# Gram and turn hand-over order within each block of the DLRM tower's static schedule

A Trainium2 kernel in raw Bass, reviewed for correctness before it was run.

## The reference

~~~python
import numpy as np
import jax
import jax.numpy as jnp
def _softmax(x, axis=-1):
    return jax.nn.softmax(x, axis=axis)
def _gelu(x):
    return jax.nn.gelu(x, approximate=True)
def _silu(x):
    return jax.nn.silu(x)
def _sigmoid(x):
    return jax.nn.sigmoid(x)
def _layernorm(x, axis=-1, eps=1e-05):
    m = jnp.mean(x, axis=axis, keepdims=True)
    v = jnp.var(x, axis=axis, keepdims=True)
    return (x - m) / jnp.sqrt(v + eps)
def _scatter_add(tgt, idx, src, axis=0):
    return tgt.at[idx].add(src)
def _segment_sum(src, seg, n):
    return jax.ops.segment_sum(src, seg, n)
kernel_name = 'mk_dlrm_tower_d1_rec_r8_f79c23'
def setup_inputs(seed: int=0):
    np.random.seed(seed)
    _w = jnp.asarray
    def _rec_inputs():
        import jax
        import jax.numpy as jnp
        _tk = jax.random.key(seed)
        ids = jnp.stack([jax.random.randint(jax.random.fold_in(_tk, 200 + f), (2048,), 0, v, jnp.int32) for f, v in enumerate([1000, 12500, 1000, 125000, 1250, 1000, 12500, 12500, 1000, 1250, 1250, 1000, 1000, 1250, 12500, 1000, 12500, 1000, 12500, 12500, 1000, 1000, 1250, 1000, 1250, 1000])], axis=1)
        tbl_0 = 0.05 * jax.random.normal(jax.random.fold_in(_tk, 500 + 0), (1000, 128), jnp.float32)
        tbl_1 = 0.05 * jax.random.normal(jax.random.fold_in(_tk, 500 + 1), (12500, 128), jnp.float32)
        tbl_2 = 0.05 * jax.random.normal(jax.random.fold_in(_tk, 500 + 2), (1000, 128), jnp.float32)
        tbl_3 = 0.05 * jax.random.normal(jax.random.fold_in(_tk, 500 + 3), (125000, 128), jnp.float32)
        tbl_4 = 0.05 * jax.random.normal(jax.random.fold_in(_tk, 500 + 4), (1250, 128), jnp.float32)
        tbl_5 = 0.05 * jax.random.normal(jax.random.fold_in(_tk, 500 + 5), (1000, 128), jnp.float32)
        tbl_6 = 0.05 * jax.random.normal(jax.random.fold_in(_tk, 500 + 6), (12500, 128), jnp.float32)
        tbl_7 = 0.05 * jax.random.normal(jax.random.fold_in(_tk, 500 + 7), (12500, 128), jnp.float32)
        tbl_8 = 0.05 * jax.random.normal(jax.random.fold_in(_tk, 500 + 8), (1000, 128), jnp.float32)
        tbl_9 = 0.05 * jax.random.normal(jax.random.fold_in(_tk, 500 + 9), (1250, 128), jnp.float32)
        tbl_10 = 0.05 * jax.random.normal(jax.random.fold_in(_tk, 500 + 10), (1250, 128), jnp.float32)
        tbl_11 = 0.05 * jax.random.normal(jax.random.fold_in(_tk, 500 + 11), (1000, 128), jnp.float32)
        tbl_12 = 0.05 * jax.random.normal(jax.random.fold_in(_tk, 500 + 12), (1000, 128), jnp.float32)
        tbl_13 = 0.05 * jax.random.normal(jax.random.fold_in(_tk, 500 + 13), (1250, 128), jnp.float32)
        tbl_14 = 0.05 * jax.random.normal(jax.random.fold_in(_tk, 500 + 14), (12500, 128), jnp.float32)
        tbl_15 = 0.05 * jax.random.normal(jax.random.fold_in(_tk, 500 + 15), (1000, 128), jnp.float32)
        tbl_16 = 0.05 * jax.random.normal(jax.random.fold_in(_tk, 500 + 16), (12500, 128), jnp.float32)
        tbl_17 = 0.05 * jax.random.normal(jax.random.fold_in(_tk, 500 + 17), (1000, 128), jnp.float32)
        tbl_18 = 0.05 * jax.random.normal(jax.random.fold_in(_tk, 500 + 18), (12500, 128), jnp.float32)
        tbl_19 = 0.05 * jax.random.normal(jax.random.fold_in(_tk, 500 + 19), (12500, 128), jnp.float32)
        tbl_20 = 0.05 * jax.random.normal(jax.random.fold_in(_tk, 500 + 20), (1000, 128), jnp.float32)
        tbl_21 = 0.05 * jax.random.normal(jax.random.fold_in(_tk, 500 + 21), (1000, 128), jnp.float32)
        tbl_22 = 0.05 * jax.random.normal(jax.random.fold_in(_tk, 500 + 22), (1250, 128), jnp.float32)
        tbl_23 = 0.05 * jax.random.normal(jax.random.fold_in(_tk, 500 + 23), (1000, 128), jnp.float32)
        tbl_24 = 0.05 * jax.random.normal(jax.random.fold_in(_tk, 500 + 24), (1250, 128), jnp.float32)
        tbl_25 = 0.05 * jax.random.normal(jax.random.fold_in(_tk, 500 + 25), (1000, 128), jnp.float32)
        _rk = jax.random.fold_in(_tk, 7)
        r_dense_features = -0.000520686 + 1.00062 * jax.random.normal(jax.random.fold_in(_rk, 101), (2048, 128), jnp.float32)
        W_top1 = 0.0405887 * jax.random.normal(jax.random.fold_in(_tk, 801), (607, 512), jnp.float32)
        W_top2 = 0.0441942 * jax.random.normal(jax.random.fold_in(_tk, 802), (512, 256), jnp.float32)
        W_top3 = 0.0625 * jax.random.normal(jax.random.fold_in(_tk, 803), (256, 1), jnp.float32)
        b_top1 = jnp.zeros((512,), jnp.float32)
        b_top2 = jnp.zeros((256,), jnp.float32)
        return (r_dense_features, ids, tbl_0, tbl_1, tbl_2, tbl_3, tbl_4, tbl_5, tbl_6, tbl_7, tbl_8, tbl_9, tbl_10, tbl_11, tbl_12, tbl_13, tbl_14, tbl_15, tbl_16, tbl_17, tbl_18, tbl_19, tbl_20, tbl_21, tbl_22, tbl_23, tbl_24, tbl_25, W_top1, b_top1, W_top2, b_top2, W_top3)
    r_dense_features, ids, tbl_0, tbl_1, tbl_2, tbl_3, tbl_4, tbl_5, tbl_6, tbl_7, tbl_8, tbl_9, tbl_10, tbl_11, tbl_12, tbl_13, tbl_14, tbl_15, tbl_16, tbl_17, tbl_18, tbl_19, tbl_20, tbl_21, tbl_22, tbl_23, tbl_24, tbl_25, W_top1, b_top1, W_top2, b_top2, W_top3 = _rec_inputs()
    def _L0_rec_setup():
        import jax, jax.numpy as jnp
        import numpy as np
        NUM_SPARSE = 26
        EMBED_DIM = 128
        BATCH = 2048
        key = jax.random.key(seed)
        k1, k2 = jax.random.split(key)
        dense_features = jax.random.normal(k1, (BATCH, EMBED_DIM), dtype=jnp.float32)
        sparse_features = jax.random.normal(k2, (BATCH, NUM_SPARSE, EMBED_DIM), dtype=jnp.float32)
        return {'dense_features': dense_features, 'sparse_features': sparse_features}
    _L0_rec_all = _L0_rec_setup()
    _L0_rec_in = {k: v for k, v in _L0_rec_all.items() if k in ()}
    del _L0_rec_all
    return {'r_dense_features': r_dense_features, 'ids': ids, 'tbl_0': tbl_0, 'tbl_1': tbl_1, 'tbl_2': tbl_2, 'tbl_3': tbl_3, 'tbl_4': tbl_4, 'tbl_5': tbl_5, 'tbl_6': tbl_6, 'tbl_7': tbl_7, 'tbl_8': tbl_8, 'tbl_9': tbl_9, 'tbl_10': tbl_10, 'tbl_11': tbl_11, 'tbl_12': tbl_12, 'tbl_13': tbl_13, 'tbl_14': tbl_14, 'tbl_15': tbl_15, 'tbl_16': tbl_16, 'tbl_17': tbl_17, 'tbl_18': tbl_18, 'tbl_19': tbl_19, 'tbl_20': tbl_20, 'tbl_21': tbl_21, 'tbl_22': tbl_22, 'tbl_23': tbl_23, 'tbl_24': tbl_24, 'tbl_25': tbl_25, 'W_top1': W_top1, 'b_top1': b_top1, 'W_top2': W_top2, 'b_top2': b_top2, 'W_top3': W_top3}
def reference(r_dense_features, ids, tbl_0, tbl_1, tbl_2, tbl_3, tbl_4, tbl_5, tbl_6, tbl_7, tbl_8, tbl_9, tbl_10, tbl_11, tbl_12, tbl_13, tbl_14, tbl_15, tbl_16, tbl_17, tbl_18, tbl_19, tbl_20, tbl_21, tbl_22, tbl_23, tbl_24, tbl_25, W_top1, b_top1, W_top2, b_top2, W_top3):
    import jax
    import jax.numpy as jnp
    def _L0_rec_ref(dense_features, sparse_features):
        import jax, jax.numpy as jnp
        import numpy as np
        NUM_SPARSE = 26
        EMBED_DIM = 128
        BATCH = 2048
        F = NUM_SPARSE + 1
        combined = jnp.concatenate([dense_features[:, None, :], sparse_features], axis=1)
        interactions = jnp.einsum('bfd,bgd->bfg', combined, combined)
        iu, ju = jnp.triu_indices(F, k=1)
        interactions_flat = interactions[:, iu, ju]
        return jnp.concatenate([dense_features, interactions_flat], axis=1)
    e = jnp.stack([tbl_0[ids[:, 0]], tbl_1[ids[:, 1]], tbl_2[ids[:, 2]], tbl_3[ids[:, 3]], tbl_4[ids[:, 4]], tbl_5[ids[:, 5]], tbl_6[ids[:, 6]], tbl_7[ids[:, 7]], tbl_8[ids[:, 8]], tbl_9[ids[:, 9]], tbl_10[ids[:, 10]], tbl_11[ids[:, 11]], tbl_12[ids[:, 12]], tbl_13[ids[:, 13]], tbl_14[ids[:, 14]], tbl_15[ids[:, 15]], tbl_16[ids[:, 16]], tbl_17[ids[:, 17]], tbl_18[ids[:, 18]], tbl_19[ids[:, 19]], tbl_20[ids[:, 20]], tbl_21[ids[:, 21]], tbl_22[ids[:, 22]], tbl_23[ids[:, 23]], tbl_24[ids[:, 24]], tbl_25[ids[:, 25]]], axis=1)
    z = _L0_rec_ref(r_dense_features, e)
    z = z.reshape(z.shape[0], -1)
    h = jnp.concatenate([z, r_dense_features], axis=1)
    h = jnp.maximum(h @ W_top1 + b_top1, 0.0)
    h = jnp.maximum(h @ W_top2 + b_top2, 0.0)
    y = h @ W_top3
    return y
_drawn_inputs = setup_inputs
def setup_inputs(seed=0):
    import zlib
    import numpy as np
    out = dict(_drawn_inputs(seed))
    spreads = {'b_top1': (0.0, 0.1), 'b_top2': (0.0, 0.1)}
    factors = {}
    for name, (base, spread) in spreads.items():
        noise = np.random.default_rng([zlib.crc32(name.encode()), seed]).standard_normal(out[name].shape)
        drawn = base * np.exp(spread * noise) if base else spread * noise
        out[name] = jnp.asarray(drawn.astype(out[name].dtype))
    for name, factor in factors.items():
        out[name] = (out[name] * factor).astype(out[name].dtype)
    return out
~~~

## The kernel before

This version deadlocked:

~~~text
DeadlockException: Deadlock detected!
simulate(): machine quiescent with 55 timeline(s) still parked — deadlock:
  core 0 I-117: parked on SemWait { wait: SyncWait { sync_type: semaphore, id: 142, ant_name: Some("hot_ready"), wait_mode: sem_ge_imm, wait_value: Some(96), wait_reg: None }, receive_overhead_ns: 0 }
  core 0 I-1655: parked on DeviceAcquire { device: Engine { engine: PE, component: WAIT_STAGE }, role: OTHER, parts: DeviceParts { mask: 65535, mode: 0 } }
  core 0 I-1655: parked on SemWait { wait: SyncWait { sync_type: semaphore, id: 143, ant_name: Some("turn_done"), wait_mode: sem_ge_imm, wait_value: Some(1), wait_reg: None }, receive_overhead_ns: 29 }
  core 0 I-1656: parked on DeviceAcquire { device: Engine { engine: PE, component: WAIT_STAGE }, role: OTHER, parts: DeviceParts { mask: 65535, mode: 0 } }
  core 0 I-1657: parked on DeviceAcquire { device: Engine { engine: PE, component: WAIT_STAGE }, role: OTHER, parts: DeviceParts { mask: 65535, mode: 0 } }
  core 0 I-1658: parked on DeviceAcquire { device: Engine { engine: PE, component: WAIT_STAGE }, role: OTHER, parts: DeviceParts { mask: 65535, mode: 0 } }
  core 0 I-1659: parked on DeviceAcquire { device: Engine { engine: PE, component: WAIT_STAGE }, role: OTHER, parts: DeviceParts { mask: 65535, mode: 0 } }
  core 0 I-1660: parked on DeviceAcquire { device: Engine { engine: PE, component: WAIT_STAGE }, role: OTHER, parts: DeviceParts { mask: 65535, mode: 0 } }
[cut]
~~~

~~~python
import numpy as np
import concourse.bass as bass
from concourse import mybir
from contextlib import ExitStack
BATCH, DIM, TABLES = 2048, 128, 26
VOCAB = [1000, 12500, 1000, 125000, 1250, 1000, 12500, 12500, 1000, 1250, 1250, 1000, 1000, 1250,
         12500, 1000, 12500, 1000, 12500, 12500, 1000, 1000, 1250, 1000, 1250, 1000]
FEATURES = TABLES + 1
PAIRS = FEATURES * (FEATURES - 1) // 2
HIDDEN1, HIDDEN2 = 512, 256
BLOCK_LOOKUPS = [11] * 4
LOOKUPS, FEWEST = max(BLOCK_LOOKUPS), min(BLOCK_LOOKUPS)
LOOKED_UP = [t for t in range(TABLES) if VOCAB[t] == 1000][:LOOKUPS]
ORDER = [t + 1 for t in LOOKED_UP] + [t + 1 for t in range(TABLES) if t not in LOOKED_UP] + [0]
GATHERED = [f - 1 for f in ORDER[FEWEST:-1]]
SIDE = FEATURES - 1
BAND = 5
BLOCK = 512
def pair_list():
    pairs = []
    for r0 in range(0, SIDE - 1, BAND):
        pairs += [(r, s) for r in range(r0, r0 + BAND) for s in range(r0 + BAND - 1, SIDE)]
    pairs.append((SIDE - 1, SIDE - 1))
    for i in range(BAND - 1):
        pairs += [(r0 + i, s) for r0 in range(0, SIDE - 1, BAND) for s in range(r0 + i, r0 + BAND - 1)]
    return pairs
def pair_rows():
    rows = []
    for r, s in pair_list():
        a, b = sorted((ORDER[r], ORDER[s + 1]))
        rows.append(DIM + a * FEATURES - a * (a + 1) // 2 + (b - a - 1))
    assert len(set(rows)) == PAIRS
    return rows
def dlrm_tower(nc, dense, ids_gathered, ids_looked_up, tables, w1_dense, w1_pairs, b1, w2, b2, w3, out):
    fp32, fp32r = mybir.dt.float32, mybir.dt.float32r
    i32, i16, u32 = mybir.dt.int32, mybir.dt.int16, mybir.dt.uint32
    ALU, ACT = mybir.AluOpType, mybir.ActivationFunctionType
    TILE = 128
    TILES = BATCH // TILE
    BLOCKS = BATCH // BLOCK
    IN_BLOCK = BLOCK // TILE
    UNITS = [(t, 2) for t in range(0, TILES, 2)]
    def grouped(features):
        n = -(-len(features) // 4)
        return [features[len(features) * e // n:len(features) * (e + 1) // n] for e in range(n)]
    GROUP = [grouped(list(range(BLOCK_LOOKUPS[t // IN_BLOCK], FEATURES))) for t in range(TILES)]
    GROUP_USES = [(t, e) for t in range(TILES) for e in range(len(GROUP[t]))]
    GROUP_NO = {use: n for n, use in enumerate(GROUP_USES)}
    ROW_SLOTS = 5
    WARM_UP = 22
    CHUNKS = 8
    HALF = 16
    KCH = [128, 128, PAIRS - 256, DIM]
    N1, N2 = HIDDEN1 // 128, HIDDEN2 // 128
    HOTS = 6
    LIDS = 2
    LOOKS = [(b, i) for b in range(BLOCKS) for i in range(BLOCK_LOOKUPS[b])]
    timed = []
    def at(time, *step):
        timed.append((time, len(timed), step))
    FIRST, LENGTH, GROUP_TIME = 90.0, 84.0, 5.0
    def begins(b):
        return 3.0 if b == 0 else 3.0 + FIRST + LENGTH * (b - 1)
    def ends(b):
        return begins(b) + (FIRST if b == 0 else LENGTH)
    def look_time(k, h):
        b, i = LOOKS[k]
        if b == 0:
            return 9.0 + 4.5 * (i + h / 2)
        return begins(b) + 0.6 + 6.4 * (i + h / 2)
    def embed_time(t, e):
        g = GROUP_NO[t, e] - GROUP_NO[t // IN_BLOCK * IN_BLOCK, 0]
        return begins(t // IN_BLOCK) + GROUP_TIME * (g + 1) + 2.9
    for i in range(LOOKUPS):
        at(-20 + i, "load", i)
        at(-8 + 0.1 * i if i < 2 else look_time(i - 2, 1) - 0.1, "high", i)
        at(-7 + 0.1 * i if i < 2 else look_time(i - 2, 1) + 0.1, "low", i)
    at(-5, "weights_load")
    for k in range(len(LOOKS)):
        at(look_time(k - LIDS, 1) + 2.0 if k >= LIDS else -30 + k, "lids", k)
        at(look_time(k - 1, 1) + 0.02 if k else -6.5, "hots", k, 0)
        at(look_time(k, 0) + 0.02 if k else -6.4, "hots", k, 1)
        for h in range(2):
            at(look_time(k, h), "look", k, h)
        at(look_time(k, 1) + 0.01, "look_out", k)
    for t in range(TILES):
        for e in range(len(GROUP[t])):
            at(embed_time(t, e), "embed", t, e)
        before = GROUP_NO[t, len(GROUP[t]) - 1] - ROW_SLOTS
        at(embed_time(*GROUP_USES[before]) + 0.1 if before >= 0 else -3, "drow", t)
    for b in range(BLOCKS):
        first = b * IN_BLOCK
        last_rows = embed_time(first + IN_BLOCK - 1, len(GROUP[first]) - 1)
        at(last_rows - 4.6, "gram", first)
        at(last_rows - 2.8, "gram", first + 1)
        at(last_rows - 0.4, "gram", first + 2)
        at(last_rows + 0.4, "gram", first + 3)
        for q in range(IN_BLOCK):
            at(last_rows + 1.0 + 0.1 * q, "turn", first + q)
        at(last_rows + 1.15, "pairs", first)
        at(last_rows + 1.25, "pairs", first + 1)
        after = ends(b)
        at(after + 2.0, "pairs", first + 2)
        at(after + 2.1, "pairs", first + 3)
        u = first // 2
        if b < BLOCKS - 1:
            plan = [(0.3, 5.0, 2.5, 19.0, 3.0, 27.0), (29.0, 33.0, 3.0, 47.0, 3.0, 55.0)]
        else:
            plan = [(0.3, 2.5, 1.5, 10.0, 1.5, 13.0), (4.2, 13.5, 1.5, 20.0, 1.5, 24.0)]
        for v, (z_at, l1_at, l1_step, l2_at, l2_step, l3_at) in enumerate(plan):
            for c in range(2):
                at(after + z_at + 0.1 * c, "z", u + v, c)
            for n in range(N1):
                at(after + l1_at + l1_step * n, "l1", u + v, n)
            for n in range(N2):
                at(after + l2_at + l2_step * n, "l2", u + v, n)
            at(after + l3_at, "l3", u + v)
    for j in range(6):
        at(58 + 2 * j, "weights", j)
    STEPS = [step for _, _, step in sorted(timed)]
    STEP_NO = {step: i for i, step in enumerate(STEPS)}
    emb_bank_of, emb_before = {}, {}
    last_step, through = [None] * 3, [-3, -2, -1]
    for now, s in enumerate(STEPS):
        if s[0] == "embed" or (s[0] == "look" and s[2] == 0):
            i = through.index(min(through))
            emb_bank_of[s], emb_before[s] = i, last_step[i]
            last_step[i] = s
            through[i] = now if s[0] == "embed" else STEP_NO["look_out", s[1]]
    placed = {s: i + 1 for i, s in enumerate(s for s in STEPS if s[0] in ("embed", "look_out"))}
    mlp_uses = [s for s in STEPS if s[0] in ("z", "l1", "l2", "l3")]
    mlp_use = {s: i for i, s in enumerate(mlp_uses)}
    for u in range(2, len(UNITS)):
        for t in (2 * u, 2 * u + 1):
            assert STEP_NO["l1", u - 2, N1 - 1] < STEP_NO["embed", t, len(GROUP[t]) - 1]
    ctx = ExitStack()
    with ctx:
        def sb(name, shape, dt=fp32):
            return ctx.enter_context(nc.sbuf_tensor(name, shape, dt))
        def sem(name):
            return ctx.enter_context(nc.semaphore(name))
        def banks(name, n, width=1):
            return [ctx.enter_context(nc.psum_tensor(f"{name}{i}", [128, 512 * width], fp32)) for i in range(n)]
        ident = sb("ident", [128, 128])
        emb = sb("emb", [128, BLOCK, FEATURES])
        room_at = nc.sbuf_base
        room = sb("room", [128, 2 * (N1 + 3) * 2 * TILE])
        UNIT = 2 * TILE
        h1h = nc.alloc_sbuf_tensor_at("h1h", [128, N1, UNIT], fp32r, offset=room_at)
        h1l = nc.alloc_sbuf_tensor_at("h1l", [128, N1, UNIT], fp32r, offset=room_at + N1 * UNIT * 4)
        zh_at = room_at + 2 * N1 * UNIT * 4
        zh = nc.alloc_sbuf_tensor_at("zh", [128, 3, UNIT], fp32r, offset=zh_at)
        zl = nc.alloc_sbuf_tensor_at("zl", [128, 3, UNIT], fp32r, offset=zh_at + 3 * UNIT * 4)
        h2 = nc.alloc_sbuf_tensor_at("h2", [128, N2, UNIT], fp32, offset=zh_at)
        w1_stage = nc.alloc_sbuf_tensor_at("w1_stage", [128, 5, HIDDEN1], fp32, offset=room_at)
        w2_stage = nc.alloc_sbuf_tensor_at("w2_stage", [128, N1, HIDDEN2], fp32, offset=room_at + 5 * HIDDEN1 * 4)
        table_at = nc.sbuf_base
        table_hl = sb("table_hl", [128, LOOKUPS, 2, CHUNKS * DIM], fp32r)
        raw = nc.alloc_sbuf_tensor_at("raw", [128, LOOKUPS, 2, CHUNKS * DIM], fp32, offset=table_at)
        rows = sb("rows", [128, ROW_SLOTS, 4, DIM])
        hot = sb("hot", [128, HOTS, BLOCK], fp32r)
        lids = sb("lids", [128, LIDS, BLOCK], i16)
        dense_h = sb("dense_h", [128, 2, UNIT], fp32r)
        dense_l = sb("dense_l", [128, 2, UNIT], fp32r)
        w1h = sb("w1h", [128, 4, HIDDEN1], fp32r)
        w1l = sb("w1l", [128, 4, HIDDEN1], fp32r)
        w2h = sb("w2h", [128, N1, HIDDEN2], fp32r)
        w2l = sb("w2l", [128, N1, HIDDEN2], fp32r)
        pairs = sb("pairs", [128, 2, PAIRS])
        turned = sb("turned", [128, 2, SIDE, 32])
        gather_ids = sb("gather_ids", [128, TILES, len(GATHERED)], i32)
        w3_sb = sb("w3_sb", [128, N2])
        b1_sb = sb("b1_sb", [128, N1])
        b2_sb = sb("b2_sb", [128, N2])
        row_number = sb("row_number", [128, CHUNKS])
        row_number_i = sb("row_number_i", [128, CHUNKS], i32)
        y_rows = sb("y_rows", [128, TILE])
        emb_ps = banks("emb_ps", 3)
        mix_ps = banks("mix_ps", 2, width=2)
        mlp_ps = banks("mlp_ps", 1)
        first_ids_in, ids_in = sem("first_ids_in"), sem("ids_in")
        rows_in = [sem(f"rows_in{s}") for s in range(ROW_SLOTS)]
        dense_in = [sem(f"dense_in{s}") for s in range(2)]
        raw_in = [sem(f"raw_in{i}") for i in range(LOOKUPS)]
        lids_in = [sem(f"lids_in{s}") for s in range(LIDS)]
        weights_in = sem("weights_in")
        y_out = sem("y_out")
        zeroed, const_ready = sem("zeroed"), sem("const_ready")
        hot_used = sem("hot_used")
        embeds_done = sem("embeds_done")
        grams_done = sem("grams_done")
        mlp_full = sem("mlp_full")
        table_high = sem("table_high")
        emb_placed = sem("emb_placed")
        pairs_done = sem("pairs_done")
        z_high = sem("z_high")
        h1_high = sem("h1_high")
        h2_ready = sem("h2_ready")
        y_ready = sem("y_ready")
        w_high = sem("w_high")
        stage_zeroed, w1_sum = sem("stage_zeroed"), sem("w1_sum")
        mix_zeroed = sem("mix_zeroed")
        table_low = sem("table_low")
        hot_ready = sem("hot_ready")
        turn_done = sem("turn_done")
        dense_low = sem("dense_low")
        z_low = sem("z_low")
        h1_low = sem("h1_low")
        w_low = sem("w_low")
        block = ctx.enter_context(nc.Block())
        def wait(engine, semaphore, count):
            if count > 0:
                engine.wait_ge(semaphore, count)
        def run(parts):
            for what, *n in STEPS:
                if what in parts:
                    parts[what](*n)
        def emb_bank(use):
            return emb_ps[emb_bank_of[use]]
        def mlp_bank(use):
            i = mlp_use[use] % 3
            return mlp_ps[0] if i == 0 else mix_ps[1][:, 512 * (i - 1):512 * i]
        def wait_emb_bank(engine, use):
            before = emb_before[use]
            if before is not None:
                what, n, e = before
                if what == "look":
                    engine.wait_ge(emb_placed, placed["look_out", n])
                elif e == len(GROUP[n]) - 1:
                    engine.wait_ge(dense_low, n + 1)
                else:
                    engine.wait_ge(emb_placed, placed[before])
        def wait_mlp_use(engine, n):
            what, u, *n = mlp_uses[n]
            if what == "z":
                engine.wait_ge(z_low, 2 * u + n[0] + 1)
            elif what == "l1":
                engine.wait_ge(h1_low, N1 * u + n[0] + 1)
            elif what == "l2":
                engine.wait_ge(h2_ready, N2 * u + n[0] + 1)
            else:
                engine.wait_ge(y_ready, u + 1)
        def turned_before(step):
            return max([t + 1 for t in range(1, TILES, 2) if STEP_NO["gram", t] < STEP_NO[step]], default=0)
        def wait_mlp_bank(engine, use):
            if mlp_use[use] >= 3:
                wait_mlp_use(engine, mlp_use[use] - 3)
            if mlp_use[use] % 3:
                wait(engine, turn_done, turned_before(use))
        def samples(t):
            return slice(t % IN_BLOCK * TILE, t % IN_BLOCK * TILE + TILE)
        def dense_part(dense_x, t):
            return dense_x[:, t // 2 % 2, t % 2 * TILE:t % 2 * TILE + TILE]
        def z_part(z_x, bank, c):
            if c == 0:
                return z_x[:, 0:2, :], bank[:, :].rearrange("p (c s) -> p c s", c=2)
            return z_x[0:KCH[2], 2, :], bank[0:KCH[2], 0:UNIT]
        @block.sync
        def _(sp):
            def load(i):
                sp.dma_start(raw[:, i, 1, :], tables[LOOKED_UP[i]].rearrange("(p c) d -> p (c d)", c=CHUNKS)) \
                    .then_inc(raw_in[i], 16)
                if i == 2:
                    sp.dma_start(gather_ids[:, 1:TILES, :], ids_gathered[:, 1:TILES, :]).then_inc(ids_in, 16)
            def load_lids(k):
                wait(sp, hot_ready, CHUNKS * (k - LIDS + 1))
                b, i = LOOKS[k]
                sp.dma_start(lids[:, k % LIDS, :],
                             ids_looked_up[i:i + 1, b * BLOCK:(b + 1) * BLOCK].to_broadcast([128, BLOCK])) \
                    .then_inc(lids_in[k % LIDS], 16)
            def drow(t):
                use = GROUP_NO[t, len(GROUP[t]) - 1]
                wait(sp, embeds_done, use - ROW_SLOTS + 1)
                sp.dma_start(rows[:, use % ROW_SLOTS, len(GROUP[t][-1]) - 1, :], dense[t * TILE:(t + 1) * TILE, :]) \
                    .then_inc(dense_in[t % 2], 16)
            def weights_load():
                sp.dma_start(w1_stage[:, 0, :], w1_pairs[0:128, :]).then_inc(weights_in, 16)
                sp.dma_start(w1_stage[:, 1, :], w1_pairs[128:256, :]).then_inc(weights_in, 16)
                sp.wait_ge(stage_zeroed, 1)
                sp.dma_start(w1_stage[0:KCH[2], 2, :], w1_pairs[256:PAIRS, :]).then_inc(weights_in, 16)
                sp.dma_start(w1_stage[:, 3, :], w1_dense[0:DIM, :]).then_inc(weights_in, 16)
                sp.dma_start(w1_stage[:, 4, :], w1_dense[DIM:2 * DIM, :]).then_inc(weights_in, 16)
                sp.dma_start(w2_stage[:, :, :], w2.rearrange("(c p) n -> p c n", p=128)).then_inc(weights_in, 16)
                sp.dma_start(w3_sb[:, :], w3).then_inc(weights_in, 16)
                sp.dma_start(b1_sb[:, :], b1).then_inc(weights_in, 16)
                sp.dma_start(b2_sb[:, :], b2).then_inc(weights_in, 16)
            sp.dma_start(gather_ids[:, 0, :], ids_gathered[:, 0, :]).then_inc(first_ids_in, 16)
            run({"load": load, "lids": load_lids, "drow": drow, "weights_load": weights_load})
        @block.gpsimd
        def _(pool):
            pool.memset(ident[:, :], 0.0).then_inc(zeroed, 1)
            pool.iota(row_number_i[:, :], pattern=[[1, CHUNKS]], base=0, channel_multiplier=CHUNKS) \
                .then_inc(zeroed, 1)
            pool.wait_ge(zeroed, 2)
            pool.affine_select(out=ident[:, :], in_=ident[:, :], compare_op=ALU.not_equal, fill=1.0,
                               base=0, pattern=[[-1, 128]], channel_multiplier=1).then_inc(const_ready, 1)
            pool.tensor_copy(row_number[:, :], row_number_i[:, :]).then_inc(const_ready, 1)
            pool.wait_ge(first_ids_in, 16)
            for t in range(TILES):
                if t == 1:
                    pool.wait_ge(ids_in, 16)
                if t % IN_BLOCK == 0:
                    wait(pool, grams_done, t)
                for e, group in enumerate(GROUP[t]):
                    use = GROUP_NO[t, e]
                    wait(pool, embeds_done, use - ROW_SLOTS + 1)
                    for q, f in enumerate(group):
                        if f < FEATURES - 1:
                            g = f - FEWEST
                            pool.indirect_dma_start(
                                out=rows[:, use % ROW_SLOTS, q, :], out_offset=None, in_=tables[GATHERED[g]],
                                in_offset=bass.IndirectOffsetOnAxis(ap=gather_ids[:, t, g:g + 1], axis=0),
                            ).then_inc(rows_in[use % ROW_SLOTS], 16)
        def rows_landed(use):
            return 16 * sum(len([f for f in GROUP[t][e] if f < FEATURES - 1])
                            for t, e in GROUP_USES[use % ROW_SLOTS:use + 1:ROW_SLOTS])
        @block.tensor
        def _(pe):
            def look(k, h):
                use, i = ("look", k, 0), LOOKS[k][1]
                bank = emb_bank(use)
                if h == 0:
                    wait_emb_bank(pe, use)
                    if k < LOOKUPS:
                        pe.wait_ge(table_low, k + 1)
                for c in range(h * CHUNKS // 2, (h + 1) * CHUNKS // 2):
                    n = k * CHUNKS + c
                    pe.wait_ge(hot_ready, n + 1)
                    cols = slice(DIM * c, DIM * c + DIM)
                    pe.matmul(bank[:, :], table_hl[:, i, 0, cols], hot[:, n % HOTS, :], start=(c == 0), stop=False)
                    pe.matmul(bank[:, :], table_hl[:, i, 1, cols], hot[:, n % HOTS, :],
                              start=False, stop=(c == CHUNKS - 1)).then_inc(hot_used, 1)
            def embed(t, e):
                use, n = ("embed", t, e), GROUP_NO[t, e]
                pe.wait_ge(rows_in[n % ROW_SLOTS], rows_landed(n))
                if e == len(GROUP[t]) - 1:
                    pe.wait_ge(dense_in[t % 2], 16 * (t // 2 + 1))
                wait_emb_bank(pe, use)
                for q in range(len(GROUP[t][e])):
                    last = pe.transpose(emb_bank(use)[:, 128 * q:128 * q + 128], rows[:, n % ROW_SLOTS, q, :], ident[:, :])
                last.then_inc(embeds_done, 1)
            def gram(t):
                b = t // IN_BLOCK
                pe.wait_ge(emb_placed, max(
                    [placed["look_out", k] for k in range(len(LOOKS)) if LOOKS[k][0] == b] +
                    [placed["embed", t, e] for e in range(len(GROUP[t]))]))
                wait(pe, turn_done, t - 1)
                if t % 2:
                    for n in range(mlp_count_before("gram", t))[-3:]:
                        if n % 3:
                            wait_mlp_use(pe, n)
                for side in range(2):
                    for q in range(HALF):
                        for j in range(4):
                            s = t % IN_BLOCK * TILE + 32 * j + HALF * side + q
                            col = 512 * side + SIDE * q
                            last = pe.matmul(mix_ps[t % 2][32 * j:32 * j + SIDE, col:col + SIDE],
                                             emb[:, s, 1:FEATURES], emb[:, s, 0:SIDE], start=True, stop=True)
                last.then_inc(grams_done, 1)
            def mlp_count_before(*step):
                return len([s for s in mlp_uses if STEP_NO[s] < STEP_NO[step]])
            def z(u, c):
                use = ("z", u, c)
                if c == 0:
                    pe.wait_ge(pairs_done, 2 * u + 2)
                wait_mlp_bank(pe, use)
                for d in ((0, 1), (2,))[c]:
                    for t in range(2):
                        at_col = UNIT * (d % 2) + TILE * t
                        last = pe.transpose(mlp_bank(use)[0:KCH[d], at_col:at_col + TILE],
                                            pairs[:, t, 128 * d:128 * d + KCH[d]], ident[:, :])
                last.then_inc(mlp_full, 1)
            def l1(u, n):
                use = ("l1", u, n)
                bank, cols = mlp_bank(use)[:, 0:UNIT], slice(128 * n, 128 * n + 128)
                if u == 0 and n == 0:
                    pe.wait_ge(w_low, 6)
                wait_mlp_bank(pe, use)
                for c in (3, 0, 1, 2):
                    if c == 3:
                        high, low = dense_h[:, u % 2, :], dense_l[:, u % 2, :]
                        pe.wait_ge(dense_low, 2 * u + 2)
                    else:
                        high, low = zh[0:KCH[c], c, :], zl[0:KCH[c], c, :]
                        pe.wait_ge(z_low, 2 * u + c // 2 + 1)
                    k = KCH[c]
                    pe.matmul(bank, w1h[0:k, c, cols], high, start=(c == 3), stop=False)
                    pe.matmul(bank, w1l[0:k, c, cols], high, start=False, stop=False)
                    last = pe.matmul(bank, w1h[0:k, c, cols], low, start=False, stop=(c == 2))
                last.then_inc(mlp_full, 1)
            def l2(u, n):
                use = ("l2", u, n)
                bank, cols = mlp_bank(use)[:, 0:UNIT], slice(128 * n, 128 * n + 128)
                wait_mlp_bank(pe, use)
                for c in range(N1):
                    pe.wait_ge(h1_low, N1 * u + c + 1)
                    pe.matmul(bank, w2h[:, c, cols], h1h[:, c, :], start=(c == 0), stop=False)
                    pe.matmul(bank, w2l[:, c, cols], h1h[:, c, :], start=False, stop=False)
                    last = pe.matmul(bank, w2h[:, c, cols], h1l[:, c, :], start=False, stop=(c == N1 - 1))
                last.then_inc(mlp_full, 1)
            def l3(u):
                use = ("l3", u)
                wait_mlp_bank(pe, use)
                pe.wait_ge(h2_ready, N2 * (u + 1))
                for c in range(N2):
                    for t in range(2):
                        last = pe.matmul(mlp_bank(use)[32 * t:32 * t + 1, 0:TILE], w3_sb[:, c:c + 1],
                                         h2[:, c, TILE * t:TILE * t + TILE], start=(c == 0), stop=(c == N2 - 1))
                last.then_inc(mlp_full, 1)
            pe.wait_ge(const_ready, 2)
            pe.wait_ge(mix_zeroed, 2)
            for _ in range(WARM_UP):
                pe.matmul(mlp_ps[0][:, 0:128], ident[:, :], ident[:, :], start=True, stop=True)
            run({"look": look, "embed": embed, "gram": gram, "z": z, "l1": l1, "l2": l2, "l3": l3})
        @block.scalar
        def _(act):
            def high(i):
                act.wait_ge(raw_in[i], 16)
                act.activation(table_hl[:, i, 0, :], raw[:, i, 1, :], ACT.Copy).then_inc(table_high, 1)
            def look_out(k):
                b, i = LOOKS[k]
                act.wait_ge(hot_used, CHUNKS * (k + 1))
                act.activation(emb[:, :, i], emb_bank(("look", k, 0))[:, :], ACT.Copy).then_inc(emb_placed, 1)
            def embed(t, e):
                use = ("embed", t, e)
                bank, n, first = emb_bank(use), len(GROUP[t][e]), GROUP[t][e][0]
                act.wait_ge(embeds_done, GROUP_NO[t, e] + 1)
                if e == len(GROUP[t]) - 1:
                    act.activation(dense_part(dense_h, t), bank[:, 128 * n - 128:128 * n], ACT.Copy)
                act.activation(emb[:, samples(t), first:first + n],
                               bank[:, 0:128 * n].rearrange("p (k s) -> p s k", k=n), ACT.Copy).then_inc(emb_placed, 1)
            def pair_copies(t):
                act.wait_ge(turn_done, t + 1)
                if t >= 2:
                    act.wait_ge(mlp_full, mlp_use["z", t // 2 - 1, 1] + 1)
                slot, col = t % 2, 0
                for r0 in range(0, SIDE - 1, BAND):
                    wide = SIDE - (r0 + BAND - 1)
                    act.activation(pairs[:, slot, col:col + BAND * wide].rearrange("p (r s) -> p r s", r=BAND),
                                   turned[:, slot, r0:r0 + BAND, r0 + BAND - 1:SIDE], ACT.Copy)
                    col += BAND * wide
                act.activation(pairs[:, slot, col:col + 1], turned[:, slot, SIDE - 1, SIDE - 1:SIDE], ACT.Copy)
                col += 1
                for i in range(BAND - 1):
                    wide = BAND - 1 - i
                    last = act.activation(
                        pairs[:, slot, col:col + BAND * wide].rearrange("p (k s) -> p k s", k=BAND),
                        bass.AP(turned, slot * SIDE * 32 + 33 * i, [[2 * SIDE * 32, 128], [33 * BAND, BAND], [1, wide]]),
                        ACT.Copy)
                    col += BAND * wide
                assert col == PAIRS
                last.then_inc(pairs_done, 1)
            def z(u, c):
                act.wait_ge(mlp_full, mlp_use["z", u, c] + 1)
                if u == 0 and c == 0:
                    act.wait_ge(w_low, 6)
                high, bank = z_part(zh, mlp_bank(("z", u, c)), c)
                act.activation(high, bank, ACT.Copy).then_inc(z_high, 1)
            def l1(u, n):
                bank = mlp_bank(("l1", u, n))[:, 0:UNIT]
                act.wait_ge(mlp_full, mlp_use["l1", u, n] + 1)
                act.activation(h1h[:, n, :], bank, ACT.Relu, bias=b1_sb[:, n:n + 1])
                act.activation(bank, bank, ACT.Relu, bias=b1_sb[:, n:n + 1]).then_inc(h1_high, 1)
            def l2(u, n):
                use = ("l2", u, n)
                act.wait_ge(mlp_full, mlp_use[use] + 1)
                act.activation(h2[:, n, :], mlp_bank(use)[:, 0:UNIT], ACT.Relu,
                               bias=b2_sb[:, n:n + 1]).then_inc(h2_ready, 1)
            def l3(u):
                use = ("l3", u)
                act.wait_ge(mlp_full, mlp_use[use] + 1)
                wait(act, y_out, 16 * u)
                act.activation(y_rows[:, :], mlp_bank(use)[:, 0:TILE], ACT.Copy).then_inc(y_ready, 1)
                act.wait_ge(y_ready, u + 1)
                act.dma_start(out[2 * u * TILE:(2 * u + 2) * TILE, :].rearrange("(t s) o -> t (s o)", t=2),
                              y_rows[0:64:32, :]).then_inc(y_out, 16)
            def weights(j):
                act.wait_ge(weights_in, 16 * 9)
                if j == 3:
                    act.wait_ge(w1_sum, 1)
                if j < 4:
                    act.activation(w1h[:, j, :], w1_stage[:, j, :], ACT.Copy).then_inc(w_high, 1)
                else:
                    half = slice(2 * (j - 4), 2 * (j - 4) + 2)
                    act.activation(w2h[:, half, :], w2_stage[:, half, :], ACT.Copy).then_inc(w_high, 1)
            run({"high": high, "look_out": look_out, "embed": embed, "pairs": pair_copies, "z": z,
                 "l1": l1, "l2": l2, "l3": l3, "weights": weights})
            act.wait_ge(y_out, 16 * len(UNITS))
        @block.vector
        def _(dve):
            def low(i):
                dve.wait_ge(table_high, i + 1)
                dve.tensor_tensor(table_hl[:, i, 1, :], raw[:, i, 1, :], table_hl[:, i, 0, :].bitcast(fp32),
                                  ALU.subtract).then_inc(table_low, 1)
            def hots(k, h):
                if h == 0:
                    dve.wait_ge(lids_in[k % LIDS], 16 * (k // LIDS + 1))
                for c in range(h * CHUNKS // 2, (h + 1) * CHUNKS // 2):
                    n = k * CHUNKS + c
                    wait(dve, hot_used, n - HOTS + 1)
                    dve.tensor_scalar(hot[:, n % HOTS, :], lids[:, k % LIDS, :],
                                      row_number[:, c:c + 1], None, ALU.is_equal).then_inc(hot_ready, 1)
            def embed(t, e):
                if e < len(GROUP[t]) - 1:
                    return
                use, n = ("embed", t, e), len(GROUP[t][e])
                dve.wait_ge(emb_placed, placed[use])
                dve.tensor_tensor(dense_part(dense_l, t), emb_bank(use)[:, 128 * n - 128:128 * n],
                                  dense_part(dense_h, t).bitcast(fp32), ALU.subtract).then_inc(dense_low, 1)
            def turn(t):
                dve.wait_ge(grams_done, t + 1)
                wait(dve, pairs_done, t - 1)
                grams = mix_ps[t % 2][:, :].rearrange("p (h x) -> p h x", h=2)[:, :, 0:SIDE * HALF]
                dve.transpose(turned[:, t % 2, :, :].rearrange("p r (h q) -> p r h q", h=2).bitcast(u32),
                              grams.rearrange("p h (q r) -> p r h q", r=SIDE).bitcast(u32)).then_inc(turn_done, 1)
            def z(u, c):
                dve.wait_ge(z_high, 2 * u + c + 1)
                low, bank = z_part(zl, mlp_bank(("z", u, c)), c)
                dve.tensor_tensor(low, bank, z_part(zh, mlp_bank(("z", u, c)), c)[0].bitcast(fp32), ALU.subtract) \
                    .then_inc(z_low, 1)
            def l1(u, n):
                dve.wait_ge(h1_high, N1 * u + n + 1)
                dve.tensor_tensor(h1l[:, n, :], mlp_bank(("l1", u, n))[:, 0:UNIT], h1h[:, n, :].bitcast(fp32),
                                  ALU.subtract).then_inc(h1_low, 1)
            def weights(j):
                if j == 0:
                    dve.wait_ge(weights_in, 16 * 9)
                    dve.tensor_tensor(w1_stage[:, 3, :], w1_stage[:, 3, :], w1_stage[:, 4, :], ALU.add) \
                        .then_inc(w1_sum, 1)
                dve.wait_ge(w_high, j + 1)
                if j < 4:
                    dve.tensor_tensor(w1l[:, j, :], w1_stage[:, j, :], w1h[:, j, :].bitcast(fp32), ALU.subtract) \
                        .then_inc(w_low, 1)
                else:
                    half = slice(2 * (j - 4), 2 * (j - 4) + 2)
                    dve.tensor_tensor(w2l[:, half, :], w2_stage[:, half, :], w2h[:, half, :].bitcast(fp32),
                                      ALU.subtract).then_inc(w_low, 1)
            dve.memset(w1_stage[:, 2, :], 0.0).then_inc(stage_zeroed, 1)
            for bank in mix_ps:
                dve.memset(bank[:, :], 0.0).then_inc(mix_zeroed, 1)
            dve.wait_ge(const_ready, 2)
            run({"low": low, "hots": hots, "embed": embed, "turn": turn, "z": z, "l1": l1, "weights": weights})
def kernel(**inputs):
    import concourse.bacc as bacc
    from concourse.bass_utils import run_bass_kernel_spmd
    ids = np.asarray(inputs["ids"])
    w1 = np.asarray(inputs["W_top1"])
    low_ids = np.ascontiguousarray(ids[:, LOOKED_UP].T).view(np.int16)[:, 0::2]
    arrays = {
        "dense": np.ascontiguousarray(inputs["r_dense_features"]),
        "ids_gathered": np.ascontiguousarray(ids[:, GATHERED].reshape(-1, 128, len(GATHERED)).transpose(1, 0, 2)),
        "ids_looked_up": np.ascontiguousarray(low_ids),
        "w1_dense": np.ascontiguousarray(np.concatenate([w1[:DIM], w1[DIM + PAIRS:]])),
        "w1_pairs": np.ascontiguousarray(w1[pair_rows()]),
        "b1": np.ascontiguousarray(np.asarray(inputs["b_top1"]).reshape(-1, 128).T),
        "w2": np.ascontiguousarray(inputs["W_top2"]),
        "b2": np.ascontiguousarray(np.asarray(inputs["b_top2"]).reshape(-1, 128).T),
        "w3": np.ascontiguousarray(np.asarray(inputs["W_top3"]).reshape(-1, 128).T),
    }
    for t in range(TABLES):
        table = np.asarray(inputs[f"tbl_{t}"])
        fill = 1024 - VOCAB[t] if t in LOOKED_UP else 0
        arrays[f"table{t}"] = np.ascontiguousarray(np.pad(table, ((0, fill), (0, 0))))
    nc = bacc.Bacc("TRN2", target_bir_lowering=False, num_devices=1, dynamic_dma_scratch_size=4096)
    ap = {name: nc.dram_tensor(name, a.shape, mybir.dt.from_np(a.dtype), kind="ExternalInput").ap()
          for name, a in arrays.items()}
    out = nc.dram_tensor("y", (BATCH, 1), mybir.dt.float32, kind="ExternalOutput").ap()
    dlrm_tower(nc, ap["dense"], ap["ids_gathered"], ap["ids_looked_up"],
               [ap[f"table{t}"] for t in range(TABLES)], ap["w1_dense"], ap["w1_pairs"],
               ap["b1"], ap["w2"], ap["b2"], ap["w3"], out)
    return run_bass_kernel_spmd(nc, [arrays], core_ids=[0]).results[0]["y"]
~~~

## The change

The kernel builds one global list of timed steps, and every engine but GpSimd walks its own share of that list in order. The change gives each tile's "turn" (the Vector transpose of the Gram matrices out of PSUM) its own time instead of queuing all four after the block's last embed. The turns of a block's first two tiles now come before that embed, after the Gram of their tile. The later Grams, which reuse `mix_ps[0]` and `mix_ps[1]`, then find their banks released while the last rows are still arriving.

~~~diff
--- before.py
+++ after.py
@@ -94,10 +94,12 @@
         at(last_rows - 4.6, "gram", first)
         at(last_rows - 2.8, "gram", first + 1)
         at(last_rows - 0.4, "gram", first + 2)
         at(last_rows + 0.4, "gram", first + 3)
-        for q in range(IN_BLOCK):
-            at(last_rows + 1.0 + 0.1 * q, "turn", first + q)
+        at(last_rows - 2.7, "turn", first)
+        at(last_rows - 0.3, "turn", first + 1)
+        at(last_rows + 1.1, "turn", first + 2)
+        at(last_rows + 1.2, "turn", first + 3)
         at(last_rows + 1.15, "pairs", first)
         at(last_rows + 1.25, "pairs", first + 1)
         after = ends(b)
         at(after + 2.0, "pairs", first + 2)
~~~

## The check

The check is the build for the chip, then a run in the instruction-level simulator with its race detector on. The run must end, and the outputs must be finite and agree with the reference within bounds. The ways it can end:

A. it passes
B. a data race: two accesses to the same memory (SBUF, PSUM or DRAM) that nothing orders, a PSUM bank conflict among them
C. a semaphore race: a wait that different increments can meet, or an increment or clear that is not ordered with a wait and can change what the wait sees
D. deadlock or hang: instructions wait on each other for ever, whether the build finds the cycle, the simulator stops, or the run times out
E. NaN or inf turns up in an output or on the way
F. wrong values: finite, but they differ from the reference by more than the check allows
G. a read of memory that was never written or still holds another tile's data, or an access out of bounds
H. the build refuses the kernel: no space, an operand or instruction that the hardware rules do not allow, or a check of the builder such as low-precision accumulation
I. the chip stops the program with an error

## The review, before the run

**The old deadlock.** For block 0, `last_rows` = 85.9. The tensor engine reached `gram(2)` at 85.5 and waited for `turn_done` ≥ 1. The Vector engine had `embed(3,3)` (85.9) ahead of `turn(0)` (86.9), and that embed needs the tensor engine's own `embed(3,3)`, which sits behind `gram(2)`. Now `turn(0)` is at 83.2 and `turn(1)` at 85.6, both before 85.9. `gram(2)` (85.5) and `gram(3)` (86.3) therefore have earlier producers.

**New order of turns and pairs.** `turn(2)` at 87.0 waits for `pairs_done` ≥ 1, which comes from `pairs(0)` at 87.05, later in the list. `pairs(0)` needs only `turn_done` ≥ 1, and no ACT step lies between that needs Vector work after `turn(2)`. `turn(3)` and `pairs(1)` behave the same way. In block 1, `turn(6)` at 177.0 needs `pairs(4)` at 177.05, which needs `turn(4)` and `z(1,1)` (122.1). No cycle.

**Other waits, found safe.**
- `hots` needs `hot_used` of at most 8k+2 (second half) or 8k-2 (first half); for k ≥ 1 the looks that supply it come earlier, and `look(0,0)`, which supplies `hots(0,1)`, needs only Vector steps ahead of `hots(0,1)`.
- `load_lids`, `drow` and the gathers wait on earlier hots and embeds.
- `mix_ps[1]` is shared by odd Grams and MLP banks 1 and 2. `wait_mlp_bank` waits on `turn_done`, and odd Grams wait on the last MLP uses.
- `turned` is guarded by `wait(dve, pairs_done, t - 1)`, and `pairs` by `mlp_full` of the earlier z.
- `emb` is rewritten only after tensor work that follows the block's Grams.
- `dense_h`/`dense_l` reuse is covered by the assert on `l1(u-2)` against the embed.
- Weight staging shares `room`; ACT's first z waits for `w_low` ≥ 6.
- `rows_in`, `dense_in` and `lids_in`, each shared by DMAs, are spaced by consumer waits from one use of the slot to the next.
- Shapes and allocation are unchanged from a version that built and ran.

**Least trusted place: `zh`/`zl` in the last block.** Both are single buffers, `[128, 3, UNIT]` with no unit index, and `h2` lies on `zh`. For blocks 0 to 2, z of the second unit (after+29.0) follows `l3` of the first (after+27.0), so tensor order protects them.

The last block uses `(0.3, 2.5, 1.5, 10.0, 1.5, 13.0), (4.2, 13.5, ...)`. With `after` = 345:
- `l1(6,0..3)` are at 347.5, 349.0, 350.5 and 352.0.
- `z(7,0)` and `z(7,1)` are at 349.2 and 349.3, between `l1(6,1)` and `l1(6,2)`.

ACT's `z(7,0)` waits only for `mlp_full` ≥ `mlp_use["z", u, c] + 1`, use number 58. It then writes `zh[:, 0:2, :]`. The tensor engine goes on to `l1(6,2)`, which still reads unit 6 from `zh`. Its waits are `z_low` ≥ 13 and 14, already met, and `h1_low` ≥ 26 for the bank of use 57. None orders that read against ACT's write. The Vector write of `zl` is equally free.

`l1(6,3)` (use 61) waits for use 58, `z_low` ≥ 15, so it reads unit 7's first chunks for unit 6. Its chunk 2 races with `z(7,1)`.

`l2(6,n)` on ACT then writes `h2` over `zh` chunks 0 and 1 before `l1(7)` at 358.5 reads them as z. Wrong values would follow even without a race detector.

No wait in this region closes into a cycle: uses 58 to 64 each wait on a use three earlier. The run should reach this point, and the detector should flag `zh` or `zl`.

**Numerics.** The high/low fp32r splits drop only the low-by-low products; no NaN source was found. `mix_ps` is zeroed before partial-quadrant reads.

Chances: A 4%, B 80%, C 2%, D 6%, E 1%, F 5%, G 1%, H 1%, I 0%.

Forecast: B

## The result

The version failed with a data race.

~~~text
RaceCondition: Single-core race (core 0)
READ(zh_51) without proper synchronization with prior op WRITE(zh_51) which is Activation instruction #392, but this READ is only synchronized with Activation instructions through #391.
Prior Instruction I-6219 : ACT Activation wait:S[mlp_full]>=59 out=[dt.float32r@zh_51_set:[[768, 128], [1, 512]]] in=[dt.float32@mix_ps1_set:[[1024, 128], [1, 512]], 0, 1, 0] func=ActivationFunctionType.Copy  update:S[z_high]++1
Current Instruction I-5415 :  PE Matmult wait:S[z_low]>=13 out=[dt.float32@mlp_ps0_set:[[512, 128], [1, 256]]] in=[dt.float32r@zh_51_set:[[768, 128], [1, 256]], dt.float32r@w1h_set+256:[[2048, 128], [1, 128]]] start_tensor_calc=False stop_tensor_calc=False tile_size=(128, 128) tile_position=(0, 0) 
~~~

## The repair

A later version passed the same check. Against the failing version:

~~~diff
--- before.py
+++ after.py
@@ -108,7 +108,7 @@
         if b < BLOCKS - 1:
             plan = [(0.3, 5.0, 2.5, 19.0, 3.0, 27.0), (29.0, 33.0, 3.0, 47.0, 3.0, 55.0)]
         else:
-            plan = [(0.3, 2.5, 1.5, 10.0, 1.5, 13.0), (4.2, 13.5, 1.5, 20.0, 1.5, 24.0)]
+            plan = [(0.3, 2.5, 1.5, 9.2, 1.5, 13.0), (8.8, 12.2, 1.5, 18.5, 1.5, 22.0)]
         for v, (z_at, l1_at, l1_step, l2_at, l2_step, l3_at) in enumerate(plan):
             for c in range(2):
                 at(after + z_at + 0.1 * c, "z", u + v, c)
@@ -145,15 +145,15 @@
             return [ctx.enter_context(nc.psum_tensor(f"{name}{i}", [128, 512 * width], fp32)) for i in range(n)]
         ident = sb("ident", [128, 128])
         emb = sb("emb", [128, BLOCK, FEATURES])
+        UNIT = 2 * TILE
         room_at = nc.sbuf_base
-        room = sb("room", [128, 2 * (N1 + 3) * 2 * TILE])
-        UNIT = 2 * TILE
+        room = sb("room", [128, 2 * (N1 + 3) * UNIT])
         h1h = nc.alloc_sbuf_tensor_at("h1h", [128, N1, UNIT], fp32r, offset=room_at)
         h1l = nc.alloc_sbuf_tensor_at("h1l", [128, N1, UNIT], fp32r, offset=room_at + N1 * UNIT * 4)
         zh_at = room_at + 2 * N1 * UNIT * 4
         zh = nc.alloc_sbuf_tensor_at("zh", [128, 3, UNIT], fp32r, offset=zh_at)
         zl = nc.alloc_sbuf_tensor_at("zl", [128, 3, UNIT], fp32r, offset=zh_at + 3 * UNIT * 4)
-        h2 = nc.alloc_sbuf_tensor_at("h2", [128, N2, UNIT], fp32, offset=zh_at)
+        h2 = sb("h2", [128, N2, UNIT])
         w1_stage = nc.alloc_sbuf_tensor_at("w1_stage", [128, 5, HIDDEN1], fp32, offset=room_at)
         w2_stage = nc.alloc_sbuf_tensor_at("w2_stage", [128, N1, HIDDEN2], fp32, offset=room_at + 5 * HIDDEN1 * 4)
         table_at = nc.sbuf_base
@@ -563,7 +563,7 @@
         table = np.asarray(inputs[f"tbl_{t}"])
         fill = 1024 - VOCAB[t] if t in LOOKED_UP else 0
         arrays[f"table{t}"] = np.ascontiguousarray(np.pad(table, ((0, fill), (0, 0))))
-    nc = bacc.Bacc("TRN2", target_bir_lowering=False, num_devices=1, dynamic_dma_scratch_size=4096)
+    nc = bacc.Bacc("TRN2", target_bir_lowering=False, num_devices=1, dynamic_dma_scratch_size=2048)
     ap = {name: nc.dram_tensor(name, a.shape, mybir.dt.from_np(a.dtype), kind="ExternalInput").ap()
           for name, a in arrays.items()}
     out = nc.dram_tensor("y", (BATCH, 1), mybir.dt.float32, kind="ExternalOutput").ap()
~~~

## Which parts matter

Each of these was run through the same check:

- the repair without its part at lines 148 to 150 (from `room_at = nc.sbuf_base`) of the failing version: passed the check
- only the part of the repair at lines 111 to 111 (from `plan = [(0.3, 2.5, 1.5, 10.0, 1.5, 13.0), (4.2, 13.5, 1.5, 20.0, 1.5, `) of the failing version: failed with a data race ("RaceCondition: Single-core race (core 0) / WRITE(h2_53) without proper synchronization with prior op READ(zh_51) which is DVE instruction #448, but this WRITE is only synchronized with DVE instructions through #447. / Prior Instruction I-7206 : DVE TensorTensor wait:S[z_high]>=15 out=[dt.float32r@zl_52_set:[[768, 128], [1, 512]]] in=[dt.float32@mlp_ps0_set:[[512, 128], [1, 512]], dt.float32@zh_51_set:[[768, 128], [1, 512]]] op=AluOpType.subtract  update:S[z_low]++1")
- only the part of the repair at lines 156 to 156 (from `h2 = nc.alloc_sbuf_tensor_at("h2", [128, N2, UNIT], fp32, offset=zh_at`) of the failing version: was refused by the build ("AssertionError: ran out of SBUF while allocating tensor gather_ids (dt.int32[128, 16, 15]); need 960B, have 96B (base=229248, top=229344) /   line 570, in kernel: dlrm_tower(nc, ap["dense"], ap["ids_gathered"], ap["ids_looked_up"], /   line 173, in dlrm_tower: gather_ids = sb("gather_ids", [128, TILES, len(GATHERED)], i32)")
- the repair without its part at lines 156 to 156 (from `h2 = nc.alloc_sbuf_tensor_at("h2", [128, N2, UNIT], fp32, offset=zh_at`) of the failing version: failed with a data race ("RaceCondition: Single-core race (core 0) / WRITE(h2_53) without proper synchronization with prior op READ(zh_51) which is DVE instruction #448, but this WRITE is only synchronized with DVE instructions through #447. / Prior Instruction I-7206 : DVE TensorTensor wait:S[z_high]>=15 out=[dt.float32r@zl_52_set:[[768, 128], [1, 512]]] in=[dt.float32@mlp_ps0_set:[[512, 128], [1, 512]], dt.float32@zh_51_set:[[768, 128], [1, 512]]] op=AluOpType.subtract  update:S[z_low]++1")
- the repair without its part at lines 566 to 566 (from `nc = bacc.Bacc("TRN2", target_bir_lowering=False, num_devices=1, dynam`) of the failing version: was refused by the build ("AssertionError: ran out of SBUF while allocating tensor gather_ids (dt.int32[128, 16, 15]); need 960B, have 96B (base=229248, top=229344) /   line 570, in kernel: dlrm_tower(nc, ap["dense"], ap["ids_gathered"], ap["ids_looked_up"], /   line 173, in dlrm_tower: gather_ids = sb("gather_ids", [128, TILES, len(GATHERED)], i32)")
- only the part of the repair at lines 148 to 150 (from `room_at = nc.sbuf_base`) of the failing version: failed with a data race, as before

## Why

**The fault.** `zh` and `zl` are single buffers, `[128, 3, UNIT]`, sized for one unit of 256 samples, with no unit index. Two units of the last block overlap in them. The cause is the plan line `plan = [(0.3, 2.5, 1.5, 10.0, 1.5, 13.0), (4.2, 13.5, 1.5, 20.0, 1.5, 24.0)]`, which the change did not touch. The earlier version stopped in a deadlock with the tensor engine parked on `turn_done` ≥ 1, so it never got this far. Moving the turns let the run reach a race that was already written.

**The count.** Each unit makes nine MLP uses: two z, four l1, two l2 and one l3. Units 0 to 5 take uses 0 to 53. With `ends(3)` = 345, the order is then:
- `z(6,0)`, `z(6,1)`: 54, 55
- `l1(6,0)`, `l1(6,1)`: 56, 57 (347.5, 349.0)
- `z(7,0)`, `z(7,1)`: 58, 59 (349.2, 349.3)
- `l1(6,2)`, `l1(6,3)`: 60, 61 (350.5, 352.0)

The message agrees. The prior write waits `mlp_full` ≥ 59, is 512 wide and reads `mix_ps1`: it is `z(7,0)`, use 58, where 58 mod 3 = 1. The current matmul waits `z_low` ≥ 13 (unit 6, chunk 0), reads `w1h` at +256 (n = 2) and writes `mlp_ps0`: it is `l1(6,2)`, use 60.

That matmul's bank wait is `h1_low` ≥ 26, from `l1(6,1)`. Through it the tensor engine knows of ACT's work up to `l1(6,1)`, the step just before `z(7,0)` in ACT's list. This fits "only synchronized with Activation instructions through #391", with the write at #392.

**The repair.** Three parts matter.
- *The plan line.* z of unit 7 moves to +8.8, after `l1(6,3)` at +7.0. `z(7,0)` becomes use 60, and ACT's wait `mlp_full` ≥ 61 then covers all of unit 6's l1 reads. Vector's write of `zl` follows ACT through `z_high`. This is a real ordering.
- *h2 in its own memory.* `h2` lay on `zh` chunks 0 and 1. `z(7,*)` still precedes `l2(6,*)`, so ACT would write `h2` over unit 7's z. The plan line alone failed with this race: the `h2` write against Vector's read of `zh` in `z(7,0)`, whose `z_high` wait is 15. A wait for that Vector read alone would not help, because `l1(7,*)` still needs `zh`. The repair without this part failed in the same way.
- *Smaller DMA scratch.* `h2` needs 2 × 256 × 4 = 2048 bytes per partition, and the scratch gives up 2048. `h2` alone, and the repair without the scratch part, were both refused for lack of SBUF ("need 960B, have 96B"). This part fixes no race; it pays for `h2`. The check passed with the smaller scratch; no run on a chip tried it.

Lines 148 to 150 are tidying: `UNIT` equals `2 * TILE`. The repair passed without them, and alone they left the data race.

**Not settled.** The other numbers in the plan line (l2 at 9.2, l1 at 12.2 and so on) were not tried apart from z at 8.8. The repair without the plan line was not run; by the code the `zh` race would remain. Putting z of unit 7 after `l3(6)`, as in blocks 0 to 2, should make both `zh` and the `h2` overlay safe at a cost in overlap; not run.

## On a chip

Yes, it would harm a chip: the architecture page of the Trainium skill says engines run in parallel and synchronise only through semaphores, so ACT may overwrite `zh` before `l1(6,2)` reads it. By the code it is worse than timing: `l1(6,3)` cannot start before `z_low` reaches 15, so its first two chunks are unit 7's data used for unit 6. That would spoil rows 1536 to 1791 of the output, and the `h2` write over `zh` before `l1(7)` would spoil rows 1792 to 2047; no run on a chip is shown.

## The review in hindsight

The forecast and the place were right. The deciding step was to expand the last block's plan into times and use numbers. It put `z(7,0)` between `l1(6,1)` and `l1(6,2)`, and then listed the `z_low` and bank waits of that l1 (it left out `dense_low` ≥ 14, which does not order ACT's write either). "None orders that read against ACT's write" is the tool's message in other words, down to `z_low` ≥ 13 and use 58.

The review did not stop at the lines that had changed. The turn hand-over closed cleanly, and the fault lay in an unchanged line that the old deadlock had kept from running.

It also named the second fault, `h2` written over `zh` before `l1(7)` reads it. The run with only the plan line repaired showed that overlay failing by itself, though the read flagged there is Vector's in `z(7,0)`, not that of `l1(7)`. No real flaw is visible in the part that decided the forecast.

## What to carry to other kernels

When a change removes a deadlock, review everything past the old stopping point as code that has never run, not only the changed lines. When a static schedule packs two units closer together, list for each buffer without a unit index the last read of the old unit and the first write of the new one, and name the wait between them. Do the same for buffers laid over one another: here, correcting the order on `zh` alone left the race through `h2`. Count the bytes before giving an overlay its own memory, since the separate `h2` fitted only once other space was released.
